# A change to a kernel

A Trainium2 kernel in Tile. Each change is traced through the code before it is run; then its result is given, and at the end why.

## The inputs

From the reference program:

~~~python
kernel_name = 'mk_conv_preact_d4_conv_nchw128_c5f77c'
~~~

The reference program's inputs, by name, type and shape:

~~~text
x: float32 [8, 128, 56, 56]
L0_conv_W_qkv: float32 [128, 384]
L0_conv_b_qkv: float32 [384]
L0_conv_lepe_w: float32 [128, 1, 3, 3]
L0_conv_lepe_b: float32 [128]
L0_conv_W_o: float32 [128, 128]
L0_conv_b_o: float32 [128]
L1_conv_gamma: float32 [128]
L1_conv_beta: float32 [128]
L1_conv_w_in: float32 [256, 128]
L1_conv_b_in: float32 [256]
L1_conv_w_ih: float32 [512, 256]
L1_conv_b_ih: float32 [512]
L1_conv_w_hh: float32 [512, 512]
L1_conv_b_hh: float32 [512]
L1_conv_w_out: float32 [128, 512]
L1_conv_b_out: float32 [128]
L2_conv_w3: float32 [128, 128, 3, 3]
L2_conv_w1: float32 [128, 128]
L2_conv_b: float32 [128, 128]
L3_conv_w1: float32 [128, 128, 3, 3]
L3_conv_w2: float32 [128, 128, 3, 3]
L3_conv_gamma1: float32 [128]
L3_conv_beta1: float32 [128]
L3_conv_mean1: float32 [128]
L3_conv_var1: float32 [128]
L3_conv_gamma2: float32 [128]
L3_conv_beta2: float32 [128]
L3_conv_mean2: float32 [128]
L3_conv_var2: float32 [128]
~~~

## The kernel

This version passes the check below. Parts that the changes do not touch are left out, as marked.

~~~python
import itertools
from contextlib import ExitStack
import numpy as np
import concourse.bass as bass
import concourse.tile as tile
from concourse import mybir
from concourse._compat import with_exitstack
F32 = mybir.dt.float32
I32 = mybir.dt.int32
U32 = mybir.dt.uint32
AF = mybir.ActivationFunctionType
ALU = mybir.AluOpType
AX = mybir.AxisListType
PSUM = bass.MemoryType.PSUM
P = 128
B = 8
HW = 56
NPX = HW * HW
NW = 7
WS = 8
NWIN = NW * NW
WPX = WS * WS
BLK = NW * WPX
NBLK = NPX // BLK
# ... lines 25 to 27 left out
KI, KH = RIN // P, RH // P
PW = HW + 2
EPS = 1e-5
NCH = 17
TC = 186
LEAD = NCH * TC - NPX
WARM = 56
CL = P // 4
VECTORS = (("gamma", 1), ("beta", 1), ("b_in", KI), ("b_ih", KH), ("b_hh", KH), ("b_out", 1))
SEAM = 4e-6
@with_exitstack
def conv_stack_kernel(ctx: ExitStack, tc: tile.TileContext, a: dict, out: bass.AP):
    nc = tc.nc
    const = ctx.enter_context(tc.tile_pool(name="const", bufs=1))
    xpool = ctx.enter_context(tc.tile_pool(name="x", bufs=1))
    small = ctx.enter_context(tc.tile_pool(name="small", bufs=2))
    dram = ctx.enter_context(tc.tile_pool(name="dram", bufs=1, space=bass.MemoryType.DRAM))
    X = xpool.tile([P, B, NPX], F32, name="X")
    xkeep = dram.tile([B, P, NPX], F32, name="xkeep")
    def load_const(name, shape, pool=None):
# ... lines 48 to 50 left out
    def load_x(b, lo, hi, engine):
        cols = slice(lo * BLK, hi * BLK)
        engine.dma_start(X[:, b, cols], a["x"][b][:, cols])
    for lo, hi in ((0, 2), (2, 4), (4, 6), (6, 7)):
# ... lines 55 to 58 left out
    root = const.tile([P, 1], F32, name="root")
# ... lines 60 to 62 left out
    def inv_std(var, n, name):
        sd = small.tile([P, n], F32, name=f"sd_{name}", tag=f"sd{n}")
        nc.scalar.activation(sd, var, AF.Sqrt, bias=eps)
# ... lines 66 to 68 left out
    def channel_stats(b, mv, name):
        st = small.tile([P, NBLK, 6], F32, name=f"st_{name}", tag="st")
        for i in range(NBLK):
            nc.vector.bn_stats(st[:, i, :], X[:, b, i * BLK : (i + 1) * BLK])
        nc.vector.bn_aggr(mv, st.rearrange("p i s -> p (i s)"))
    def group_stats(mean, var, n, psum, tag, name):
        pm = psum.tile([P, n], F32, name=f"pm_{name}", tag=tag)
        nc.tensor.matmul(pm, gavg, mean, start=True, stop=True)
        gm = small.tile([P, n], F32, name=f"gm_{name}", tag=f"gm{n}")
# ... lines 78 to 86 left out
    def group_norm(b, psum, tag, name, mv=None):
        if mv is None:
            mv = small.tile([P, 2], F32, name=f"mv_{name}", tag="mv")
            channel_stats(b, mv, name)
        gm, _, pv = group_stats(mv[:, 0:1], mv[:, 1:2], 1, psum, tag, name)
        _, r = inv_std(pv, 1, name)
        return gm, r
    keep = ctx.enter_context(tc.tile_pool(name="keep", bufs=1))
    broken = keep.tile([1, 1], I32, name="broken")
    held = keep.tile([P, KH * (NCH - 1) * B // 16], F32, name="held")
    between = ExitStack()
    samp = between.enter_context(tc.tile_pool(name="samp", bufs=2))
    with ExitStack() as l0:
# ... lines 100 to 119 left out
        for lo, hi in ((0, 4), (4, 7)):
# ... lines 121 to 140 left out
        qs, ks, selrs, v3s, lepes, os_, st1, norms = {}, {}, {}, {}, {}, {}, {}, {}
        later, tails = [], []
        def fill(pe, end=None, scalar=False):
# ... lines 144 to 154 left out
        def measure(b):
            st = norms[b] = {}
            mv = small.tile([P, 2], F32, name=f"mv0_{b}", tag="mv0", bufs=3)
            stt = small.tile([P, NBLK, 6], F32, name=f"st0_{b}", tag="st0", bufs=3)
            def stats(i):
                nc.vector.bn_stats(stt[:, i, :], X[:, b, i * BLK : (i + 1) * BLK])
                if i == NBLK - 1:
                    nc.vector.bn_aggr(mv, stt.rearrange("p i s -> p (i s)"))
            def mean_mm():
                st["pm"] = psum([P, 1], f"pm0_{b}")
                nc.tensor.matmul(st["pm"], gavg, mv[:, 0:1], start=True, stop=True)
            def mean_end():
                st["gm"] = small.tile([P, 1], F32, name=f"gm0_{b}", tag="gm0", bufs=4)
                nc.vector.tensor_copy(st["gm"], st["pm"])
                d = small.tile([P, 1], F32, name=f"d0_{b}", tag="d0")
                nc.vector.tensor_sub(d, mv[:, 0:1], st["gm"])
                st["e"] = small.tile([P, 1], F32, name=f"e0_{b}", tag="e0")
                nc.vector.tensor_mul(st["e"], d, d)
                nc.vector.tensor_add(st["e"], st["e"], mv[:, 1:2])
            def var_mm():
                st["pv"] = psum([P, 1], f"pv0_{b}")
                nc.tensor.matmul(st["pv"], gavg, st["e"], start=True, stop=True)
            def first_root():
                sd = small.tile([P, 1], F32, name="sd0", tag="sd1")
# ... lines 179 to 181 left out
                st["off"] = small.tile([P, 1], F32, name="off", tag="off", bufs=1)
                nc.vector.tensor_scalar(st["off"], st["gm"], st["r"], -1.0, ALU.mult, ALU.mult)
# ... lines 184 to 197 left out
        def preparation(b):
            st = norms.pop(b)
            xm = samp.tile([P, NWIN], F32, name=f"xm_{b}", tag="xm", bufs=1)
            first = samp.tile([P, NWIN, WPX], F32, name="vp_first", tag="kT") if b == 0 else None
# ... lines 202 to 209 left out
                    nc.vector.tensor_scalar(dst, src, st["gm"], st["r"], ALU.subtract, ALU.mult)
            def sums(i):
                wins = slice(i * NW, (i + 1) * NW)
                nc.vector.tensor_reduce(xm[:, wins], xw[:, wins, :], AX.X, ALU.add)
            def normal(i):
                normalise(i)
                sums(i)
# ... lines 217 to 266 left out
                    nc.tensor.matmul(st["pw"][:, s], wqkv[:, s * P : (s + 1) * P], xm, start=True, stop=True)
# ... lines 268 to 271 left out
                    nc.vector.tensor_scalar(t, st["pw"][:, s], mul, bias, ALU.mult, ALU.add)
# ... lines 273 to 297 left out
        def queries(b, i):
# ... lines 299 to 302 left out
            def end():
# ... lines 304 to 309 left out
        def neighbours(b, i):
            t = strip.tile([3 * CL, 4, (WS + 2) * PW], F32, name=f"v3_{b}_{i}", tag="v3", bufs=1)
            flat = vimg[b % 2].rearrange("(g c) u v -> c g (u v)", c=CL)
# ... lines 313 to 318 left out
        def depthwise(b, i):
            st = {}
            def mm():
                rows = v3s.pop((b, i)).rearrange("p g (u v) -> p g u v", v=PW)
# ... lines 323 to 329 left out
            def end():
# ... lines 331 to 340 left out
        def project(b, i):
            st, cols = {}, slice(i * BLK, (i + 1) * BLK)
            def mm():
                st["py"] = ps_p.tile([P, BLK], F32, name=f"py_{b}_{i}", tag="pp")
# ... lines 345 to 347 left out
            def end():
                nc.vector.scalar_tensor_tensor(X[:, b, cols], st["py"], bo, X[:, b, cols], ALU.add, ALU.add)
                later.append(lambda: nc.gpsimd.dma_start(xkeep[b][:, cols], X[:, b, cols]))
                tails.append(stats)
            def stats():
                if i == 0:
                    st1[b] = small.tile([P, NBLK, 6], F32, name=f"st1_{b}", tag="st1")
                nc.vector.bn_stats(st1[b][:, i, :], X[:, b, cols])
                if i == NW - 1:
                    nc.vector.bn_aggr(mv1[:, b, :], st1[b].rearrange("p i s -> p (i s)"))
# ... lines 358 to 474 left out
        END, FIRST = B * NWIN // 2, -2
        LIGHT, ONE, LONG = range(3)
        MANY = 11
# ... lines 478 to 482 left out
        def job(ready, due, get, scalar=False, size=ONE, name=None, behind=()):
# ... lines 484 to 488 left out
        ET = mybir.EngineType
        order = l0.enter_context(ExitStack())
        order.enter_context(tc.manual_schedule(engines={ET.PE, ET.Activation, ET.DVE, ET.Pool}))
# ... lines 492 to 499 left out
        stats, mean, var = made[measure, 0] = measure(0)
# ... lines 501 to 507 left out
        _, keys, image, pixels, means, route, normalise, sums = made[preparation, 0] = preparation(0)
# ... lines 509 to 527 left out
        def second():
# ... lines 529 to 544 left out
        for b in range(1, B):
            at = [FIRST + 1] * NBLK if b == 1 else [pair_of(b - 2, 0) + i for i in range(NBLK)]
# ... lines 547 to 554 left out
            at = [pair_of(b - 1, i * NW) - 6 for i in range(NBLK)]
            if b == 1:
                at = [max(t, 2 + 2 * i) for i, t in enumerate(at)]
# ... lines 558 to 569 left out
        for p in range(FIRST, END + 6):
# ... lines 571 to 573 left out
            one = next((t for t in ready if not t[4]), None)
            if long:
                one, two = one if len(ready) > MANY else None, long
            else:
                two = next((t for t in ready if t is not one), None)
# ... lines 579 to 630 left out
        for p in range(FIRST, END + 6):
            now, then = 0 <= p < END, 0 <= p + 1 < END
            one, two, light = (t and t[3]() for t in plan[p])
# ... lines 634 to 664 left out
        for _ in range(n):
            nc.tensor.matmul(t, gavg, gavg, start=True, stop=True)
    with ExitStack() as l1:
        c1 = l1.enter_context(tc.tile_pool(name="c1", bufs=1))
        pre = ExitStack()
        ps_1 = pre.enter_context(tc.tile_pool(name="ps_1", bufs=1, space=PSUM))
        whh, wih, win_t, wout = weights
        at = np.cumsum([0] + [n for _, n in VECTORS])
        gamma, beta, bin_, bih, bhh, bout = (vecs[:, lo:hi] for lo, hi in zip(at, at[1:]))
        borders = pre.enter_context(ExitStack())
        borders.enter_context(tc.manual_schedule(engines={mybir.EngineType.PE}))
# ... lines 676 to 684 left out
        gm, d, pv = group_stats(mean, var, B, ps_1, "pa", "l1")
        warm(14, ps_1, "pa")
        sd, r = inv_std(pv, B, "l1")
# ... lines 688 to 700 left out
        vb = c1.tile([P, 1], F32, name="vb1")
# ... lines 702 to 710 left out
        row = fast.enter_context(tc.tile_pool(name="row", bufs=2))
        ps_r = fast.enter_context(tc.tile_pool(name="ps_r", bufs=2, space=PSUM))
        ps_a = fast.enter_context(tc.tile_pool(name="ps_a", bufs=2, space=PSUM))
        def pieces(t):
            c = 0 if t >= LEAD else 1
            at = c * TC + t - LEAD
# ... lines 717 to 720 left out
        tiles = [rest[:, :, lo:hi] for lo, hi in zip(cuts, cuts[1:])]
        tiles.insert(-1, own_[:, : cuts[-2] - LEAD])
        tiles.append(own_[:, cuts[-2] - LEAD :])
        def stats(j):
            nc.vector.bn_stats(st2[:, j, :], tiles[j])
# ... lines 726 to 731 left out
        def prepare(s):
            xn = row.tile([P, 2, NCH, B], F32, name=f"xn_{s}", tag="xn")
            engine = nc.gpsimd if s else nc.vector
            for t in range(2):
                c, src = pieces(pixel(s) + t)
                if c:
                    nc.gpsimd.memset(xn[:, t, :c], 0.0)
                nc.gpsimd.tensor_tensor(
                    xn[:, t, c:], src,
                    ctr.rearrange("p (o b) -> p o b", o=1).broadcast_to((P, NCH - c, B)), ALU.subtract,
                )
                engine.tensor_tensor(
                    xn[:, t, c:], xn[:, t, c:],
                    scl.rearrange("p (o b) -> p o b", o=1).broadcast_to((P, NCH - c, B)), ALU.mult,
                )
            inp = row.tile([P, KI, 2, NCH, B], F32, name=f"inp_{s}", tag="inp")
            for m in range(KI):
                pi = ps_a.tile([P, 2, NCH, B], F32, name=f"pi_{s}_{m}", tag="pi")
                nc.tensor.matmul(pi, win_t[:, m * P : (m + 1) * P], xn, start=True, stop=True)
                th = row.tile([P, 2, NCH, B], F32, name=f"th_{s}_{m}", tag="th")
                nc.scalar.activation(th, pi, AF.Tanh, bias=bine[:, m : m + 1])
                nc.vector.scalar_tensor_tensor(
                    inp[:, m], pi, bine[:, m : m + 1], th, ALU.add, ALU.subtract,
                )
            return inp
# ... lines 757 to 760 left out
        def step(s, x, prev, hs, between=None):
            ps = [ps_r.tile([P, 2, NCH, B], F32, name=f"ps_{s}_{f}", tag=f"ps{f}") for f in range(2)]
            fresh = known(s) is None
# ... lines 764 to 777 left out
            if s < WARM:
                g = row.tile([P, KH, NCH, B], F32, name=f"gk_{s}", tag="gk", bufs=4)
                for m in range(KH):
                    nc.vector.tensor_scalar(g[:, m], ps[m // 2][:, m % 2], bg[:, m : m + 1], None, ALU.add)
# ... lines 782 to 785 left out
            for f in range(2):
                if prev:
                    mm(f, (2, 3), True)
                if fresh:
                    for i in range(2):
                        m = 2 * f + i
                        nc.scalar.activation(hs[f][:, s % 2, i], ps[f][:, i], AF.Tanh, bias=bg[:, m : m + 1])
                else:
                    v = row.tile([P, 2, NCH, B], F32, name=f"v_{s}_{f}", tag=f"v{f}")
                    nc.vector.tensor_tensor(v, ps[f], x[:, 2 * f : 2 * f + 2], ALU.add)
                    nc.scalar.activation(hs[f][:, s % 2], v, AF.Tanh)
        def outputs(s, hs):
            po = ps_a.tile([P, 2, NCH, B], F32, name=f"po_{s}", tag="po")
            def part(ks):
                for k in ks:
                    nc.tensor.matmul(po, wout[:, k, :], hs[k // 2][:, :, k % 2], start=(k == 0), stop=(k == KH - 1))
            def end():
                part((2, 3))
                for t in range(2):
                    c, dst = pieces(pixel(s) + t)
                    nc.vector.scalar_tensor_tensor(dst, po[:, t, c:], bout, dst, ALU.add, ALU.add)
            return [lambda: part((0, 1)), end]
        with tc.manual_schedule(engines={mybir.EngineType.PE}):
            END = WARM + TC
            x, prev, todo = prepare(0), None, []
            done = cuts[1:-1]
            for s in range(0, END, 2):
                hs = [row.tile([P, 2, 2, NCH, B], F32, name=f"hs{f}_{s}", tag=f"hs{f}", bufs=3) for f in range(2)]
                for t in range(2):
                    if known(s) is not None:
                        x = recall(s + t)
                    if todo:
                        todo.pop(0)()
                    step(s + t, x, hs if t else prev, hs)
                    if t == 0 and s + 2 < END and known(s + 2) is None:
                        nxt = prepare(s + 2)
# ... lines 822 to 824 left out
                if done and s >= WARM and pixel(s) > done[0] + 1:
                    stats(len(cuts) - 2 - len(done))
                    if len(done) == 1:
                        stats(len(cuts) - 2)
                    done.pop(0)
                x, prev = nxt, hs
                if s >= WARM:
                    todo = outputs(s, hs)
                if s + 2 == WARM:
                    first = [row.tile([P, 2, 2, NCH, B], F32, name=f"first{f}", tag=f"hs{f}", bufs=3) for f in range(2)]
                    for f in range(2):
                        nc.vector.tensor_copy(first[f][:, 1, :, 1:, :], hs[f][:, 1, :, : NCH - 1, :])
                        nc.gpsimd.memset(first[f][:, 1, :, 0, :], 0.0)
                        nc.gpsimd.tensor_copy(seam[:, 2 * f : 2 * f + 2], hs[f][:, 1, :, : NCH - 1, :])
                    prev = first
# ... lines 840 to 842 left out
            for j in range(len(tiles) - 2, len(tiles)):
                stats(j)
# ... lines 845 to 851 left out
        while part.shape[1] > held.shape[1]:
            half = part.shape[1] // 2
            out_ = part[:, :half] if half > held.shape[1] else held
            nc.gpsimd.tensor_tensor(out_, part[:, :half], part[:, half:], ALU.mult)
            part = out_
        nc.scalar.activation(root, prev[1][:, 1, 1, 0, 0:1], AF.Sqrt, bias=eps, scale=0.0)
        fast.close()
    between.close()
    def convolutions(held=None):
        with ExitStack() as l2:
            c2 = l2.enter_context(tc.tile_pool(name="c2", bufs=1))
            few = l2.enter_context(tc.tile_pool(name="few", bufs=2))
            ps_g = l2.enter_context(tc.tile_pool(name="ps_g", bufs=2, space=PSUM))
            def padded(pool, name, shape):
                p = pool.tile(shape, F32, name=name, tag=name)
                if len(shape) == 3:
                    nc.gpsimd.memset(p[:, 0:PW:PW - 1, :], 0.0)
                    nc.gpsimd.memset(p[:, :, 0:PW:PW - 1], 0.0)
                else:
                    nc.gpsimd.memset(p[:, :, 0:PW:PW - 1, :], 0.0)
                return p
            pad3 = padded(c2, "pad3", [P, PW, PW])
            p2 = ExitStack()
            pool2 = p2.enter_context(tc.tile_pool(name="pool2", bufs=1))
            ps_c = p2.enter_context(tc.tile_pool(name="ps_c", bufs=4, space=PSUM))
            pads = [pad3, padded(pool2, "pad2", [P, PW, PW])]
            g3 = pool2.tile([3 * CL, 4, PW * PW], F32, name="g3")
# ... lines 879 to 883 left out
            nc.sync.dma_start(m1, a["m1"])
            bmat = pool2.tile([P, P], F32, name="bmat")
            nc.sync.dma_start(bmat, a["L2_conv_b"])
            bsum = few.tile([P, 1], F32, name="bsum")
            bnv = few.tile([P, 2, 4], F32, name="bnv")
            for k in range(2):
                for v, n in enumerate(("gamma", "beta", "mean", "var")):
                    nc.sync.dma_start(
                        bnv[:, k, v : v + 1], a[f"L3_conv_{n}{k + 1}"].rearrange("(p o) -> p o", o=1)
                    )
            bns = few.tile([P, 2, 2], F32, name="bns")
            bn = [(bns[:, k, 0:1], bns[:, k, 1:2]) for k in range(2)]
            rows3 = g3.rearrange("p r (u v) -> p r u v", v=PW)
            CH = (0, 10, 18, 34, 50, PW)
            class Norm:
                def __init__(self, b, name, st=None):
                    self.b, self.name = b, name
                    self.mv = few.tile([P, 2], F32, name=f"mv_{name}", tag="mv2", bufs=3)
                    self.st = few.tile([P, NBLK, 6], F32, name=f"st_{name}", tag="st2") if st is None else st
                    self.known = st is not None
                def stats(self, i):
                    if not self.known:
                        nc.vector.bn_stats(self.st[:, i, :], X[:, self.b, i * BLK : (i + 1) * BLK])
                    if i == NBLK - 1:
                        nc.vector.bn_aggr(self.mv, self.st.rearrange("p i s -> p (i s)"))
                def mean_mm(self):
                    self.pm = ps_g.tile([P, 1], F32, name=f"pm_{self.name}", tag="pg")
                    nc.tensor.matmul(self.pm, gavg, self.mv[:, 0:1], start=True, stop=True)
                def mean_end(self):
                    self.gm = few.tile([P, 1], F32, name=f"gm_{self.name}", tag="gm2")
                    nc.vector.tensor_copy(self.gm, self.pm)
                    self.e = few.tile([P, 1], F32, name=f"e_{self.name}", tag="e2")
                    nc.vector.tensor_sub(self.e, self.mv[:, 0:1], self.gm)
                    nc.vector.tensor_mul(self.e, self.e, self.e)
                    nc.vector.tensor_add(self.e, self.e, self.mv[:, 1:2])
                def var_mm(self):
                    self.pv = ps_g.tile([P, 1], F32, name=f"pv_{self.name}", tag="pg")
                    nc.tensor.matmul(self.pv, gavg, self.e, start=True, stop=True)
# ... lines 922 to 931 stand in the diff
                        X[:, self.b, (lo - 1) * HW : (hi - 1) * HW].rearrange("p (u v) -> p u v", v=HW),
                        self.gm, self.r, ALU.subtract, ALU.mult,
                    )
            def spread(b, c):
                flat = pads[b % 2].rearrange("p u v -> p (u v)")
                lo, hi = CH[c] * PW, CH[c + 1] * PW
                for r in range(4):
                    for k in range(3):
                        n = hi - lo - k
                        dst = g3[k * CL : (k + 1) * CL, r, lo : lo + n]
                        src = flat[r * CL : (r + 1) * CL, lo + k : lo + k + n]
                        if r == k:
                            nc.scalar.copy(dst, src)
                        else:
                            (nc.sync, nc.gpsimd)[(r + k) % 2].dma_start(dst, src)
            pcs = {}
            def within(n):
                i = n % NBLK
                pcs[n] = ps_c.tile([P, WS, HW], F32, name=f"pc2_{n}", tag="pc")
                for dy in range(3):
                    for r in range(4):
                        nc.tensor.matmul(
                            pcs[n][r * CL : (r + 1) * CL], w3[:, dy, r, :],
                            rows3[:, r, i * WS + dy : i * WS + dy + WS, :HW], start=(dy == 0), stop=False,
                        )
            def between(n):
                b, i = divmod(n, NBLK)
                nc.tensor.matmul(
                    pcs[n], w1, pads[b % 2][:, 1 + i * WS : 1 + (i + 1) * WS, 1 : 1 + HW], start=False, stop=True
                )
            def add(n):
                b, i = divmod(n, NBLK)
                cols = slice(i * BLK, (i + 1) * BLK)
                nc.vector.scalar_tensor_tensor(
                    X[:, b, cols], pcs.pop(n).rearrange("p u v -> p (u v)"), bsum, X[:, b, cols], ALU.add, ALU.add
                )
# ... lines 968 to 983 stand in the diff
                    ga, be, me, va = (bnv[:, k, v : v + 1] for v in range(4))
                    sd = few.tile([P, 1], F32, name=f"sdb{k}", tag="sdb")
                    nc.scalar.activation(sd, va, AF.Sqrt, bias=eps)
                    nc.vector.reciprocal(sc, sd)
                    nc.vector.tensor_mul(sc, sc, ga)
                    nc.vector.tensor_mul(sh, me, sc)
                    nc.vector.tensor_sub(sh, be, sh)
            def judge():
                ones = few.tile([P, 1], F32, name="ones")
                worst = few.tile([P, 1], F32, name="worst")
                def gather():
                    nc.vector.memset(ones, 1.0)
                    nc.vector.tensor_reduce(worst, held, AX.X, ALU.min)
                def count():
                    pn = ps_g.tile([1, 1], F32, name="pn", tag="pg")
                    nc.tensor.matmul(pn, worst, ones, start=True, stop=True)
                    nc.vector.tensor_scalar(broken, pn, P - 0.5, None, ALU.is_lt)
                return gather, count
            ET = mybir.EngineType
            weights, verdict = [], None
            norms = [Norm(0, "l2_0", known if held is not None else None), Norm(1, "l2_1")]
            with ExitStack() as order:
                if held is not None:
                    order.enter_context(tc.manual_schedule(engines={ET.PE, ET.Activation, ET.DVE, ET.Pool}))
                for i in range(NBLK):
                    norms[0].stats(i)
                warm(8, ps_g, "pg")
                norms[0].mean_mm()
                norms[0].mean_end()
                norms[0].var_mm()
                warm(26, ps_g, "pg")
                norms[1].stats(0)
                norms[0].root()
                for c in range(5):
                    norms[0].normal([c])
                    spread(0, c)
                nc.vector.tensor_mul(w1, w1, m1)
                nc.vector.tensor_reduce(bsum, bmat, AX.X, ALU.add)
                for i in range(1, NBLK):
                    norms[1].stats(i)
                for n in range(B * NBLK):
                    b, i = divmod(n, NBLK)
                    if i == 0 and b + 2 <= B:
                        norms.append(Norm((b + 2) % B, f"l2_{b + 2}"))
                    then = norms[b + 1]
                    within(n)
                    if i == 1:
                        then.mean_mm()
                        then.mean_end()
                    if i == 2:
                        then.var_mm()
                        then.root()
                    if n % 2:
                        between(n - 1)
                        between(n)
                        add(n - 1)
                        add(n)
                    if i == 3:
                        then.normal([0, 1])
                        then.normal([2])
                        then.normal([3, 4])
                    if b + 1 < B:
                        for c in {3: (0, 1), 4: (2,), 6: (3, 4)}.get(i, ()):
                            spread(b + 1, c)
                    if b + 2 <= B:
                        norms[b + 2].stats(i)
                    if held is not None and b == 1 and i in (3, 5):
                        verdict = verdict or judge()
                        verdict[i == 5]()
                    if (b, i) == (1, 4):
                        batch_norms()
                    if i == 0 and b in (1, 3):
                        weights.append(transformed(f"w{(b + 1) // 2}c_t"))
                    if 1 <= b <= 4 and i >= 3:
                        for f in weights[-1][1][i - 3 + 4 * ((b - 1) % 2) :][:1]:
                            f()
            (ua, _), (ub, _) = weights
# ... lines 1061 to 1145 stand in the diff
    with tc.If(flag > 0):
        for b in range(B):
            nc.sync.dma_start(X[:, b, :], xkeep[b])
        with ExitStack() as l1:
            c1 = l1.enter_context(tc.tile_pool(name="c1b", bufs=1))
            sequential_rnn(tc, a, X, c1, *rnn_weights(nc, c1, a), bine, bg, bout, ctr, scl)
        convolutions()
def rnn_weights(nc, pool, a):
    win_t = pool.tile([P, RIN], F32, name="win_t")
    nc.sync.dma_start(win_t, a["w_in_t"])
    wih = pool.tile([P, KI, RH], F32, name="wih")
    nc.sync.dma_start(wih, a["w_ih_t"].rearrange("(k p) h -> p k h", p=P))
    whh = pool.tile([P, KH, RH], F32, name="whh")
    nc.sync.dma_start(whh, a["w_hh_t"].rearrange("(k p) h -> p k h", p=P))
    wout = pool.tile([P, KH, P], F32, name="wout")
    nc.sync.dma_start(wout, a["w_out_t"].rearrange("(k p) o -> p k o", p=P))
    return win_t, wih, whh, wout
def sequential_rnn(tc, a, X, c1, win_t, wih, whh, wout, bine, bg, bout, ctr, scl):
    nc = tc.nc
    with ExitStack() as st:
        seq = st.enter_context(tc.tile_pool(name="seq", bufs=1))
        row = st.enter_context(tc.tile_pool(name="seqrow", bufs=2))
        ps_r = st.enter_context(tc.tile_pool(name="sps_r", bufs=1, space=PSUM))
        ps_h = st.enter_context(tc.tile_pool(name="sps_h", bufs=1, space=PSUM))
        ps_a = st.enter_context(tc.tile_pool(name="sps_a", bufs=2, space=PSUM))
        _sequential_rnn(tc, a, X, seq, row, ps_r, ps_h, ps_a, win_t, wih, whh, wout, bine, bg, bout, ctr, scl)
def _sequential_rnn(tc, a, X, c1, row, ps_r, ps_h, ps_a, win_t, wih, whh, wout, bine, bg, bout, ctr, scl):
    nc = tc.nc
    xg = [c1.tile([P, HW, KH, B], F32, name=f"xg{i}", tag=f"xg{i}") for i in range(2)]
    hs = [
        [c1.tile([P, HW, 2, 32], F32, name=f"hs{i}{f}", tag=f"hs{i}{f}") for f in range(2)]
        for i in range(2)
    ]
    for h in hs[0] + hs[1]:
        nc.gpsimd.memset(h, 0.0)
    hsum = c1.tile([P, B], F32, name="hsum")
    nc.sync.dma_start(hsum, a["hsum"])
    RB = HW * B
    uid = itertools.count()
    def gate_inputs(off, dst):
        u = next(uid)
        state = {}
        def norm():
            xn = row.tile([P, HW, B], F32, name=f"xn_{u}", tag="xn")
            view = xn.rearrange("p t b -> p b t")
            nc.gpsimd.tensor_tensor(
                view, X[:, :, bass.ds(off, HW)],
                ctr.rearrange("p (b o) -> p b o", o=1).broadcast_to((P, B, HW)), ALU.subtract,
            )
            nc.gpsimd.tensor_tensor(
                xn, xn, scl.rearrange("p (o b) -> p o b", o=1).broadcast_to((P, HW, B)), ALU.mult
            )
            state["xn"] = xn.rearrange("p t b -> p (t b)")
            state["inp"] = row.tile([P, KI, RB], F32, name=f"inp_{u}", tag="inp")
        def shrink(m):
            pi = ps_a.tile([P, RB], F32, name=f"pi_{u}_{m}", tag="pa")
            nc.tensor.matmul(pi, win_t[:, m * P : (m + 1) * P], state["xn"], start=True, stop=True)
            th = row.tile([P, RB], F32, name=f"th_{u}_{m}", tag="th")
            nc.scalar.activation(th, pi, AF.Tanh, bias=bine[:, m : m + 1])
            nc.vector.scalar_tensor_tensor(
                state["inp"][:, m, :], pi, bine[:, m : m + 1], th, ALU.add, ALU.subtract
            )
        def gate_mm(m, k):
            if k == 0:
                state[m] = ps_a.tile([P, HW, B], F32, name=f"pg_{u}_{m}", tag="pa")
# ... lines 1211 to 1215 left out
            if k == KI - 1:
                nc.scalar.activation(dst[:, :, m, :], state[m], AF.Identity, bias=bg[:, m : m + 1])
        steps = [norm] + [lambda m=m: shrink(m) for m in range(KI)]
        steps += [lambda m=m, k=k: gate_mm(m, k) for m in range(KH) for k in range(KI)]
        return steps
    def outputs(off, h):
        u = next(uid)
        state = {}
        def mm(k):
            if k == 0:
                state["po"] = ps_a.tile([P, HW, B], F32, name=f"po_{u}", tag="pa")
            nc.tensor.matmul(state["po"], wout[:, k, :], h[k // 2][:, :, k % 2, :B], start=(k == 0), stop=(k == KH - 1))
            if k == KH - 1:
                xr = X[:, :, bass.ds(off, HW)]
                nc.vector.scalar_tensor_tensor(
                    xr, state["po"].rearrange("p t b -> p b t"), bout, xr, ALU.add, ALU.add
                )
        return [lambda k=k: mm(k) for k in range(KH)]
    def recur(i, between):
        u = next(uid)
        todo = list(between)
        every = HW / max(1, len(todo))
        for t in range(HW):
            src, at = (hs[i], t - 1) if t else (hs[1 - i], HW - 1)
            pa = [ps_r.tile([P, RH // 2], F32, name=f"pa_{u}_{t}_{f}", tag=f"pa{f}") for f in range(2)]
            for f in range(2):
                for k in range(KH):
                    nc.tensor.matmul(
                        pa[f][32 * k : 32 * k + 32, :], src[k // 2][:, at, k % 2, :],
# ... lines 1245 to 1255 left out
            while todo and (len(between) - len(todo)) * every <= t:
                todo.pop(0)()
        for step in todo:
            step()
    def row_pair(off, last):
        recur(0, gate_inputs(off + HW, xg[1]))
        recur(1, outputs(off, hs[0]) + ([] if last else gate_inputs(off + 2 * HW, xg[0])))
        for step in outputs(off + HW, hs[1]):
# ... lines 1264 to 1266 left out
    npair = HW // 2
    with tc.For_i(0, npair - 1, 1) as i:
        row_pair(i * (2 * HW), False)
    row_pair((npair - 1) * 2 * HW, True)
ORDER = np.arange(P).reshape(CL, 4).T.reshape(P)
def _layouts(inputs):
    g = {k: np.asarray(v) for k, v in inputs.items()}
    ch = np.arange(P)
    one = np.float32
    same = ORDER[:, None] % 4 == ORDER[None, :] % 4
    conv = lambda w: w[ORDER][:, ORDER].transpose(1, 2, 3, 0).reshape(P, 9, P)
    w3 = conv(g["L2_conv_w3"]).reshape(4, CL, 3, 3, 4, CL)
    lepe = np.zeros((3, CL, 3, 4, CL), one)
# ... lines 1280 to 1282 left out
    a = {
# ... lines 1284 to 1293 left out
        "ident": np.eye(P, dtype=one),
        "gavg": (ORDER[:, None] // 4 == ORDER[None, :] // 4).astype(one) / one(4),
        "hmask": (ch[:, None] // 16 % 2 == np.arange(2)[None, :]).astype(one),
        "own": (ch[:, None] // 64 == ch[None, :] // 16 % 2).astype(one),
        "hsum": (ch[:, None] % 32 == np.arange(B)[None, :]).astype(one),
        "m1": (~same).astype(one),
# ... lines 1300 to 1314 left out
def kernel(**inputs):
# ... lines 1316 to 1319 left out
    for name, v in _layouts(inputs).items():
        arrays[f"in_{name}_dram"] = v
        aps[name] = nc.dram_tensor(f"in_{name}_dram", v.shape, mybir.dt.from_np(v.dtype), kind="ExternalInput").ap()
# ... lines 1323 to 1328 left out
~~~

## The check

Each version is built for the chip and then run in the instruction-level simulator with its race detector on. The run must end, and the outputs must be finite and agree with the reference within bounds. A version can fail by a data race, a semaphore race, a deadlock, NaN or inf, wrong values, a read of memory that it has not written, or a refusal by the build. The simulator fills memory that was never written with NaN and refuses most reads of bytes that still belong to an earlier tile. Tile gives a tile its slot at its first write; tiles of one tag take their slots in the order in which the code first writes them, while other ready work may be reordered; a deadlock over slots is found when the kernel is built.

## Change 1, to the kernel above

~~~diff
--- before.py
+++ after.py
@@ -922,10 +922,12 @@
                 def root(self):
                     self.sd = few.tile([P, 1], F32, name=f"sd_{self.name}", tag="sd2")
                     nc.scalar.activation(self.sd, self.pv, AF.Sqrt, bias=eps)
+                def invert(self):
+                    self.r = few.tile([P, 1], F32, name=f"r_{self.name}", tag="r2")
+                    nc.vector.reciprocal(self.r, self.sd)
                 def normal(self, cs):
                     if cs[0] == 0:
-                        self.r = few.tile([P, 1], F32, name=f"r_{self.name}", tag="r2")
-                        nc.vector.reciprocal(self.r, self.sd)
+                        self.invert()
                     lo, hi = max(CH[cs[0]], 1), min(CH[cs[-1] + 1], PW - 1)
                     nc.vector.tensor_scalar(
                         pads[self.b % 2][:, lo:hi, 1 : 1 + HW],
@@ -968,16 +970,23 @@
             def transformed(name):
                 w = pool2.tile([P, 9, P], F32, name=f"t_{name}", tag="t")
                 nc.sync.dma_start(w, a[name])
-                u = c2.tile([P, 3, 4, P], F32, name=f"u_{name}", tag=f"u_{name}")
-                g = w.rearrange("p (y x) o -> p y x o", x=3)
-                one, two = u[:, :, 1, :], u[:, :, 2, :]
+                u = c2.tile([P, 3, 6, P], F32, name=f"u_{name}", tag=f"u_{name}")
+                g = w.rearrange("p (y x) o -> p x y o", x=3)
+                at = u.rearrange("p y k o -> p k y o")
+                dve = nc.vector
+                def first():
+                    dve.tensor_scalar(at[:, 0], g[:, 0], 0.25, None, ALU.mult)
+                    dve.tensor_copy(at[:, 5], g[:, 2])
                 return u, [
-                    lambda: nc.vector.tensor_copy(u[:, :, 0, :], g[:, :, 0, :]),
-                    lambda: nc.vector.tensor_copy(u[:, :, 3, :], g[:, :, 2, :]),
-                    lambda: nc.vector.tensor_add(two, g[:, :, 0, :], g[:, :, 2, :]),
-                    lambda: nc.vector.tensor_add(one, two, g[:, :, 1, :]),
-                    lambda: nc.vector.tensor_sub(two, two, g[:, :, 1, :]),
-                    lambda: nc.vector.tensor_scalar(u[:, :, 1:3, :], u[:, :, 1:3, :], 0.5, None, ALU.mult),
+                    first,
+                    lambda: dve.tensor_add(at[:, 2], g[:, 0], g[:, 2]),
+                    lambda: dve.tensor_add(at[:, 1], at[:, 2], g[:, 1]),
+                    lambda: dve.tensor_sub(at[:, 2], at[:, 2], g[:, 1]),
+                    lambda: dve.scalar_tensor_tensor(at[:, 4], g[:, 2], 4.0, g[:, 0], ALU.mult, ALU.add),
+                    lambda: dve.scalar_tensor_tensor(at[:, 3], g[:, 1], 2.0, at[:, 4], ALU.mult, ALU.add),
+                    lambda: dve.scalar_tensor_tensor(at[:, 4], g[:, 1], -2.0, at[:, 4], ALU.mult, ALU.add),
+                    lambda: (dve.tensor_scalar(at[:, 1:3], at[:, 1:3], -1.0 / 6, None, ALU.mult),
+                             dve.tensor_scalar(at[:, 3:5], at[:, 3:5], 1.0 / 24, None, ALU.mult)),
                 ]
             def batch_norms():
                 for k, (sc, sh) in enumerate(bn):
@@ -1061,85 +1070,152 @@
             p2.close()
             c3 = l2.enter_context(tc.tile_pool(name="c3", bufs=1))
             blk = l2.enter_context(tc.tile_pool(name="blk", bufs=2))
-            ps_w = l2.enter_context(tc.tile_pool(name="ps_w", bufs=3, space=PSUM))
-            H2 = HW // 2
-            va = padded(c3, "va", [P, 4, PW, H2])
-            vb = padded(c3, "vb", [P, 4, PW, H2])
+            ps_w = l2.enter_context(tc.tile_pool(name="ps_w", bufs=2, space=PSUM))
+            RB, H4 = 14, HW // 4
+            NB = HW // RB
+            CUT = (1, 2 + RB, 2 + 2 * RB, 2 + 3 * RB, PW - 1)
+            va = padded(c3, "va", [P, 6, PW, H4])
+            vb = padded(c3, "vb", [P, 6, PW, H4])
             edges = []
             for i in range(2):
-                e = c3.tile([P, WS, PW], F32, name=f"edge{i}", tag=f"edge{i}")
+                e = c3.tile([P, RB, PW], F32, name=f"edge{i}", tag=f"edge{i}")
                 nc.gpsimd.memset(e[:, :, 0:PW:PW - 1], 0.0)
                 edges.append(e)
-            def column_sums(v, rows, img):
-                d = [img[:, :, k : k + 2 * H2 - 1 : 2] for k in range(4)]
-                nc.gpsimd.tensor_tensor(v[:, 0, rows, :], d[0], d[2], ALU.subtract)
-                nc.vector.tensor_tensor(v[:, 1, rows, :], d[1], d[2], ALU.add)
-                nc.vector.tensor_tensor(v[:, 2, rows, :], d[2], d[1], ALU.subtract)
-                nc.gpsimd.tensor_tensor(v[:, 3, rows, :], d[1], d[3], ALU.subtract)
-            def conv3(u, v, i, name):
-                pc = ps_w.tile([P, 4, 256], F32, name=name, tag="pw")
-                m = [pc[:, k, : WS * H2].rearrange("p (y x) -> p y x", x=H2) for k in range(4)]
-                for k in (1, 2, 0, 3):
+            def column_sums(v, lo, img, name, quick=False):
+                n = img.shape[1]
+                rows = slice(lo, lo + n)
+                low, high = (img[:, :, k : k + HW].rearrange("p r (t k) -> p k r t", k=4) for k in (0, 2))
+                ab, ce, fg = (
+                    blk.tile([P, 2, RB + 1, H4], F32, name=f"{k}_{name}", tag=k, bufs=1 + (k == "ce"))[:, :, :n]
+                    for k in ("ab", "ce", "fg")
+                )
+                other = nc.vector if quick else nc.gpsimd
+                def differences():
+                    for k in range(2):
+                        nc.vector.scalar_tensor_tensor(
+                            ab[:, k], low[:, 1 + k], -4.0, high[:, 1 + k], ALU.mult, ALU.add
+                        )
+                    other.tensor_tensor(ce, high[:, 1:3], low[:, 1:3], ALU.subtract)
+                    nc.gpsimd.tensor_tensor(fg, low[:, 0:4:3], high[:, 0:4:3], ALU.subtract)
+                    other.tensor_tensor(v[:, 1, rows], ab[:, 1], ab[:, 0], ALU.add)
+                    other.tensor_tensor(v[:, 2, rows], ab[:, 1], ab[:, 0], ALU.subtract)
+                def ends():
+                    for k, m in ((3, 2.0), (4, -2.0)):
+                        nc.vector.scalar_tensor_tensor(v[:, k, rows], ce[:, 0], m, ce[:, 1], ALU.mult, ALU.add)
+                    nc.vector.scalar_tensor_tensor(v[:, 0, rows], fg[:, 0], 4.0, ce[:, 1], ALU.mult, ALU.add)
+                    nc.vector.scalar_tensor_tensor(v[:, 5, rows], ce[:, 0], -4.0, fg[:, 1], ALU.mult, ALU.subtract)
+                return differences, ends
+            def products(u, v, i, name):
+                pc = ps_w.tile([P, 3, 2, 256], F32, name=name, tag="pw")
+                for k, (bank, half) in ((1, (0, 0)), (3, (0, 1)), (2, (1, 0)), (4, (1, 1)), (0, (2, 0)), (5, (2, 1))):
                     for dy in range(3):
                         nc.tensor.matmul(
-                            m[k], u[:, dy, k, :], v[:, k, i * WS + dy : i * WS + dy + WS, :],
-                            start=(dy == 0), stop=(dy == 2),
+                            pc[:, bank, half, : RB * H4].rearrange("p (y x) -> p y x", x=H4), u[:, dy, k, :],
+                            v[:, k, i * RB + dy : i * RB + dy + RB, :], start=(dy == 0), stop=(dy == 2),
                         )
-                c = blk.tile([P, WS, H2], F32, name=f"c_{name}", tag="c")
-                nc.scalar.copy(c, m[1])
-                t = blk.tile([P, 2, WS, H2], F32, name=f"t_{name}", tag="t")
-                nc.vector.tensor_tensor(t[:, 0], c, m[2], ALU.add)
-                nc.vector.tensor_tensor(t[:, 1], c, m[2], ALU.subtract)
-                y = blk.tile([P, WS, H2, 2], F32, name=f"y_{name}", tag="yy")
-                nc.vector.tensor_tensor(y[:, :, :, 0], t[:, 0], m[0], ALU.add)
-                nc.vector.tensor_tensor(y[:, :, :, 1], t[:, 1], m[3], ALU.subtract)
+                return pc
+            def outputs(pc, name):
+                shape = [P, 2, RB * H4]
+                m = [pc[:, k, :, : RB * H4] for k in range(3)]
+                c, c2_, s, d, w = (
+                    blk.tile(shape, F32, name=f"{k}_{name}", tag=k, bufs=2 - (k == "cc"))
+                    for k in ("c", "cc", "s", "d", "w")
+                )
+                nc.scalar.copy(c, m[0])
+                nc.scalar.copy(c2_, m[1])
+                nc.vector.tensor_tensor(s, c, m[1], ALU.add)
+                nc.gpsimd.tensor_tensor(d, c, c2_, ALU.subtract)
+                nc.gpsimd.tensor_tensor(w[:, 0], s[:, 0], s[:, 1], ALU.add)
+                y = blk.tile([P, RB, H4, 4], F32, name=f"y_{name}", tag="y", bufs=3)
+                at = y.rearrange("p y x o -> p o (y x)")
+                nc.vector.scalar_tensor_tensor(at[:, 2], s[:, 1], 4.0, s[:, 0], ALU.mult, ALU.add)
+                nc.vector.scalar_tensor_tensor(at[:, 1], d[:, 1], 2.0, d[:, 0], ALU.mult, ALU.add)
+                nc.vector.scalar_tensor_tensor(w[:, 1], d[:, 1], 8.0, d[:, 0], ALU.mult, ALU.add)
+                nc.vector.tensor_tensor(at[:, 0:4:3], w, m[2], ALU.add)
                 return y.rearrange("p y x o -> p y (x o)")
-            def shift(b, gm, r):
-                sh = small.tile([P, 1], F32, name=f"sh_{b}", tag="sh")
-                nc.vector.tensor_mul(sh, gm, r)
-                nc.vector.tensor_sub(sh, bn[1][1], sh)
-                return dict(r=r, sh=sh)
-            def prepare(b):
-                end = {}
-                mv = small.tile([P, 2], F32, name=f"mv3_{b}", tag="mv")
-                def norm():
-                    gm, r = group_norm(b, ps_g, "pg", f"l3_{b}", mv)
-                    nc.vector.tensor_scalar(
-                        pad3[:, 1 : 1 + HW, 1 : 1 + HW], X[:, b, :].rearrange("p (u v) -> p u v", v=HW),
-                        gm, r, ALU.subtract, ALU.mult,
-                    )
-                    end.update(shift(b, gm, r))
-                half = HW // 2
-                sums = lambda y: column_sums(va, slice(1 + y, 1 + y + half), pad3[:, 1 + y : 1 + y + half, :])
-                stats = lambda: channel_stats(b, mv, f"l3_{b}")
-                return end, [stats, norm, lambda: sums(0), lambda: sums(half)]
-            def layer3(b, end):
-                then, steps = prepare(b + 1) if b + 1 < B else (None, [])
-                for i in range(NBLK):
-                    y = conv3(ua, va, i, f"pc3a_{b}_{i}")
-                    mid = edges[(b * NBLK + i) % len(edges)]
+            def shift(norm):
+                off = few.tile([P, 1], F32, name=f"off_{norm.name}", tag="off")
+                nc.vector.tensor_scalar(off, norm.gm, norm.r, -1.0, ALU.mult, ALU.mult)
+                sh = few.tile([P, 1], F32, name=f"sh_{norm.name}", tag="sh")
+                nc.vector.tensor_add(sh, bn[1][1], off)
+                norm.off, norm.sh = off, sh
+            def normal(norm, k):
+                lo, hi = CUT[k], CUT[k + 1]
+                nc.scalar.activation(
+                    pad3[:, lo:hi, 1 : 1 + HW],
+                    X[:, norm.b, (lo - 1) * HW : (hi - 1) * HW].rearrange("p (u v) -> p u v", v=HW),
+                    AF.Identity, bias=norm.off, scale=norm.r,
+                )
+            waiting = []
+            def settle():
+                for f in waiting:
+                    f()
+                waiting.clear()
+            def into_va(name, k, quick=False):
+                return column_sums(va, CUT[k], pad3[:, CUT[k] : CUT[k + 1], :], f"{name}_{k}", quick)
+            def layer3(b, norm, begin):
+                then = Norm(b + 1, f"l3_{b + 1}") if b + 1 < B else None
+                for i in range(NB):
+                    name = f"pc3a_{b}_{i}"
+                    pc = products(ua, va, i, name)
+                    if then and i == 2:
+                        then.mean_mm()
+                    if then and i == 3:
+                        then.var_mm()
+                    for f in begin.get(i, ()):
+                        f()
+                    y = outputs(pc, name)
+                    mid = edges[i % 2]
                     nc.scalar.activation(mid[:, :, 1 : 1 + HW], y, AF.Relu, bias=bn[0][1], scale=bn[0][0])
-                    column_sums(vb, slice(1 + i * WS, 1 + (i + 1) * WS), mid)
-                    if i == NBLK - 2 and steps:
-                        steps.pop(0)()
-                for i in range(NBLK):
-                    cols = slice(i * BLK, (i + 1) * BLK)
-                    y = conv3(ub, vb, i, f"pc3b_{b}_{i}")
-                    u = blk.tile([P, WS, HW], F32, name=f"u_{b}_{i}", tag="u")
-                    nc.scalar.activation(u, y, AF.Identity, bias=end["sh"], scale=bn[1][0])
-                    u = u.rearrange("p u v -> p (u v)")
-                    nc.vector.scalar_tensor_tensor(u, X[:, b, cols], end["r"], u, ALU.mult, ALU.add)
-                    y = blk.tile([P, BLK], F32, name=f"y_{b}_{i}", tag="y")
-                    nc.vector.scalar_tensor_tensor(y, u, 0.0, X[:, b, cols], ALU.max, ALU.add)
-                    nc.sync.dma_start(out[b][:, cols], y)
-                    if steps:
-                        steps.pop(0)()
+                    settle()
+                    first, second = column_sums(vb, 1 + i * RB, mid, name)
+                    if then and i == 0:
+                        for k in range(4):
+                            then.stats(k)
+                    first()
+                    waiting.append(second)
+                    if then and i == 1:
+                        for k in range(4, NBLK):
+                            then.stats(k)
+                    if then and i == 2:
+                        then.mean_end()
+                    if then and i == 3:
+                        then.root()
+                        then.invert()
+                        shift(then)
+                        normal(then, 0)
+                        normal(then, 1)
+                for i in range(NB):
+                    name = f"pc3b_{b}_{i}"
+                    pc = products(ub, vb, i, name)
+                    y = outputs(pc, name)
+                    nc.scalar.activation(y, y, AF.Identity, bias=norm.sh, scale=bn[1][0])
+                    settle()
+                    if then:
+                        first, second = into_va(f"va_{b}", i)
+                        first()
+                        waiting.append(second)
+                        if i < 2:
+                            normal(then, i + 2)
+                    flat, cols = y.rearrange("p u v -> p (u v)"), slice(i * RB * HW, (i + 1) * RB * HW)
+                    def residual(flat=flat, cols=cols):
+                        nc.vector.scalar_tensor_tensor(flat, X[:, b, cols], norm.r, flat, ALU.mult, ALU.add)
+                        nc.vector.scalar_tensor_tensor(flat, flat, 0.0, X[:, b, cols], ALU.max, ALU.add)
+                        nc.sync.dma_start(out[b][:, cols], flat)
+                    waiting.insert(0, residual)
                 return then
-            for lo, hi in ((1, 11), (11, 27), (27, 43), (43, 57)):
-                column_sums(va, slice(lo, hi), pad3[:, lo:hi, :])
-            end = shift(0, norms[B].gm, norms[B].r)
-            for b in range(B):
-                end = layer3(b, end)
+            with ExitStack() as order:
+                if held is not None:
+                    order.enter_context(tc.manual_schedule(engines={ET.PE, ET.Activation, ET.DVE, ET.Pool}))
+                norm = norms[B]
+                parts = [into_va("begin", k, True) for k in range(2)]
+                for f in itertools.chain(*parts):
+                    f()
+                shift(norm)
+                begin = {k - 2: [lambda k=k: [f() for f in into_va("begin", k)]] for k in (2, 3)}
+                for b in range(B):
+                    norm = layer3(b, norm, {} if b else begin)
+                settle()
     convolutions(held)
     flag = nc.values_load(broken[0:1, 0:1], min_val=0, max_val=1,
                           skip_runtime_bounds_check_because="the result of a comparison")
~~~

### Trace

1. The hunks in order.
 - `Norm`: the reciprocal moves into `invert()`, and `normal` calls it when `cs[0] == 0`. Tag `r2` is unchanged.
 - `transformed`: `u` becomes `[P, 3, 6, P]` in `c2`, and there are 8 steps instead of 6, all on the Vector engine.
 - `ps_w`: `bufs=2`, with tile `[P, 3, 2, 256]`. `va`/`vb` become `[P, 6, 58, 14]` and the edges `[P, 14, 58]`.
 - `column_sums`: returns two closures and uses tags `ab`, `ce`, `fg` in `blk`.
 - `products`/`outputs`: tags `c`, `cc`, `s`, `d`, `w`, `y`.
 - `layer3`: has a `waiting` list, `settle`, a `begin` dict, and a `manual_schedule` around the whole of it.

2. Transformed weights. The driver picks `[i - 3 + 4 * ((b - 1) % 2) :][:1]` for i = 3..6. At b=1 that gives steps 0..3, and at b=2 steps 4..7. All 8 run once before the next `t` load at b=3. Values: k=0 is g0/4, k=5 is g2, k=1,2 are -(g0±g1+g2)/6, and k=3,4 are (g0±2g1+4g2)/24. This is the usual F(4,3) filter set.

3. Data sums. `low[k]` is d[4t+k] and `high[k]` is d[4t+2+k]. Then ab = (d3-4d1, d4-4d2), ce = (d3-d1, d4-d2), fg = (d0-d2, d3-d5). v0 = 4fg0+ce1 = 4d0-5d2+d4 and v5 = -4ce0-fg1 = 4d1-5d3+d5, both as required. v1..v4 follow in the same way. The outputs also check: at[1] = d0+2·d1, at[2] = s0+4·s1, and w+m[2] gives columns 0 and 3. The arithmetic is right.

4. PSUM. One `pw` tile is 3·2·256·4 = 6144 B, or 3 banks, and two of them take 6. `ps_g` takes 2, so 8 in all. Two groups share a bank (k=1 and k=3). The second `start` clears only the written bits of a group that has already finished its three dy, and the Trainium skill's PSUM page says that such a clear leaves the data alone. Each Vector instruction has at most one PSUM tensor input (`m[1]` or `m[2]`), and Pool touches only SBUF. These are legal.

5. Space. X is 100352 B. `c2` holds 13456 + 2·9216 = 31888. `c3` holds 2·19488 + 2·3248 = 45472. `blk` holds 4·1680 + 9·1568 + 3·3136 = 30240. The sum is 207952 B of about 212992, leaving about 5040 B for `const`, `small`, `few` and `keep`, and `const`, `small` and `keep` have tiles in lines left out. The total cannot be formed, so nothing is concluded from it.

6. Row coverage. CUT = (1, 16, 30, 44, 57), so pieces have 15, 14, 14 and 13 rows, within `RB + 1` = 15. `products(ua, va, 1)` reads rows 14..29, which are pieces 0 and 1. Trip 2 reads 28..43 and needs piece 2, emitted by `begin[0]`. Trip 3 reads 42..57 and needs piece 3, emitted by `begin[1]`. In the second loop the last `vb` second half is settled at i=0, after `products(ub, vb, 0)`, which reads only rows 0..15. Writers precede readers in the text.

7. Slots of `ab`, `ce`, `fg`: does any new tile of a tag get its first write while the older one still has a reader later in the text? The line `bufs=1 + (k == "ce")` gives ab 1, ce 2, fg 1. `fg` is written by Pool in `differences()` and read by the Vector engine in `ends()`. The main path puts `settle()` before `first()`, so the pending `ends()` of the previous piece is emitted before the next `fg` write. That path closes.

8. The start path. `for f in itertools.chain(*parts): f()` runs differences, ends, differences, ends for pieces 0 and 1, so `fg` is free each time. In `layer3(0)`, trip i=0, `begin[0]` runs piece 2 whole while `waiting` is empty. Then `first()` of `pc3a_0_0` writes `fg_pc3a_0_0` on Pool into the only slot, and `waiting.append(second)` postpones its reader.

9. Trip i=1 of `layer3(0)`. The text order is `products`, then `for f in begin.get(i, ())`, then `outputs`, the Relu, and `settle()`. `begin` has keys 0 and 1, so `begin[1]` runs here, with `waiting` = [ends of pc3a_0_0]. It calls `into_va("begin", 3)` and both closures:
 - Pool: `nc.gpsimd.tensor_tensor(fg, low[:, 0:4:3], ...)` writes `fg_begin_3`, the first write of a new `fg` tile. It needs the slot of `fg_pc3a_0_0`.
 - Vector: ends of begin_3 reads `fg[:, 0]` and `fg[:, 1]`.
 - Only afterwards, in `settle()`, Vector: ends of pc3a_0_0, the last reader of `fg_pc3a_0_0`.

10. Could reordering save it? The pending `ends` depends only on `ce` and `fg` of pc3a_0_0, so a free scheduler might run it ahead. But `convolutions(held)` passes a tile, so `held is not None` enters `manual_schedule` with PE, Activation, DVE and Pool, which by its name and use holds those engines to the written order. On the Vector queue, the ends of begin_3 stand before the ends of pc3a_0_0. The cycle is: the Pool write of `fg_begin_3` waits for the release of `fg_pc3a_0_0`; that release waits for the Vector ends of pc3a_0_0; those stand behind the Vector ends of begin_3; and those wait for the Pool write. Nothing breaks it.

11. Do `ab` and `ce` add to this? `ab` has no reader outside `differences`, so its slot is free. `ce` has two slots: `ce_pc3a_0_0` holds one, and `ce_begin_3` takes the one that begin_2 left. Only `fg` closes the cycle.

12. Remaining places. In `outputs`, `y` has 3 slots. In the second loop a residual holds y of trip i-1 until the `settle()` of trip i, so at most two are needed. `cc` with one slot is read by the Pool `d` before the next copy. In the second loop, `first()` for `va` follows `settle()`. `normal(then, 0)` at i=3 comes after `begin[1]` has read `pad3`. These close.

13. Weighing. The arithmetic, banks and row coverage hold; the space total stays open. The circular wait over the single `fg` slot at b=0, i=1 is certain under the fixed engine order, and it would be found when the kernel is built. The forecast is a deadlock.

Verdict before the run: it deadlocks (chance of passing: 6 in 100).

### Result

The version deadlocked.

~~~text
DeadlockException: Deadlock detected!
Tile fg_begin_3_43138 (needed by I-43142, InstTensorTensor from kernel.py::1099) is waiting for a slot of tag 'fg' of pool 'blk' (bufs=1); all of that tag's slots are held by fg_pc3a_0_0_43106.
If the tiles on a line above must be live at the same time, raise bufs= for their tag or give some of them another tag.
  line 1400, in kernel: with tile.TileContext(nc) as tc:
~~~

## Trying a fix

Step 9 found this fault: `fg_begin_3_43138`, wanted by I-43142, waits for the one `fg` slot in `blk` (bufs=1), held by `fg_pc3a_0_0_43106` until `settle()`. The repair must settle before `begin` opens a piece; `settle` heading each `begin` list needs no further slot.

~~~diff
--- before.py
+++ after.py
@@ -1213,5 +1213,5 @@
                     f()
                 shift(norm)
-                begin = {k - 2: [lambda k=k: [f() for f in into_va("begin", k)]] for k in (2, 3)}
+                begin = {k - 2: [settle, lambda k=k: [f() for f in into_va("begin", k)]] for k in (2, 3)}
                 for b in range(B):
                     norm = layer3(b, norm, {} if b else begin)
~~~

At trip 1 the Vector ends of `pc3a_0_0` now stand before the first write of `fg_begin_3`, and their inputs are already written. At trip 0 `waiting` is empty, and the later `settle()` of trip 1 finds an empty list. No tile or byte is added. Every other printed `first()` already follows a `settle()`. What stays open is a fault hidden behind this one, such as the space total or a bound in left-out lines. Chance of passing: 85 in 100.

The patched version passed the check.

The run confirms that flushing the list before each `begin` piece removes the cycle and that nothing behind it fails the check; the patched version was not run on a chip. The patch cures the fault with the tiles and slots unchanged. It gives up one delay: the ends of `pc3a_0_0` now precede the `outputs` of trip 1. At trip 0 the added `settle` does nothing. The printed code shows no other place to mend.

## Why change 1 failed

The rule is that a new tile of a one-slot tag can be written only after the last access to the older tile, so under a fixed engine order that access may not stand behind anything that needs the new tile. The slot count comes from `bufs=1 + (k == "ce")`, and the message confirms it; the Vector order comes from the code. Before the change `column_sums` wrote straight into `v`, with no such tile and no postponed reader.

On a chip. The build stops while the instructions are being ordered, so no program exists and nothing reaches a chip.

The trace in hindsight. The forecast of a deadlock was right. Steps 8, 9 and 10 decided it, and they hold: the first placed the holder, the second the early write, the third the order that cannot give way.

Step 10 took the effect of `manual_schedule` from its name and use, which is an inference; the message agrees with it. Step 11's claim that only `fg` closes the cycle matches the tag named, and the passing run shows no second cycle. Step 5 left the space total open; the patched version keeps the same tiles and builds, so they fit. The trace named no second fault, and the run showed none.

To carry over. When a change puts off a tile's last reader through a list of closures and fixes the engine order, check every path that writes a new tile of that tag while all its slots are held, start-up paths included. The postponed reader must stand ahead of everything that needs the new tile; a flush of that list before the write sees to it.
